# A change to a kernel

A Trainium2 kernel in raw Bass. Each change is traced through the code before it is run; then its result is given, and at the end why.

## The inputs

From the reference program:

~~~python
kernel_name = 'mk_flamingo_gated_d1_seqx_r4_5b9086'
~~~

The reference program's inputs, by name, type and shape:

~~~text
x: float32 [4, 512, 256]
ctx_1024: float32 [4, 512, 256]
g_xattn: float32 [1]
g_ffn: float32 [1]
L0_xattn_Wq: float32 [256, 256]
L0_xattn_bq: float32 [256]
L0_xattn_Wk: float32 [256, 256]
L0_xattn_bk: float32 [256]
L0_xattn_Wv: float32 [256, 256]
L0_xattn_bv: float32 [256]
L0_xattn_Wo: float32 [256, 256]
L0_xattn_bo: float32 [256]
L0_ffn_q_node_w: float32 [15, 256]
L0_ffn_q_node_b: float32 [15]
L0_ffn_q_w1: float32 [16, 256, 64]
L0_ffn_q_b1: float32 [16, 64]
L0_ffn_q_w2: float32 [16, 64, 256]
L0_ffn_q_b2: float32 [16, 256]
L0_ffn_k_node_w: float32 [15, 256]
L0_ffn_k_node_b: float32 [15]
L0_ffn_k_w1: float32 [16, 256, 64]
L0_ffn_k_b1: float32 [16, 64]
L0_ffn_k_w2: float32 [16, 64, 256]
L0_ffn_k_b2: float32 [16, 256]
L0_ffn_v_node_w: float32 [15, 256]
L0_ffn_v_node_b: float32 [15]
L0_ffn_v_w1: float32 [16, 256, 64]
L0_ffn_v_b1: float32 [16, 64]
L0_ffn_v_w2: float32 [16, 64, 256]
L0_ffn_v_b2: float32 [16, 256]
~~~

## The kernel

This version passes the check below. Parts that the changes do not touch are left out, as marked.

~~~python
import concourse.bass as bass
from concourse import mybir
from contextlib import ExitStack
F32 = mybir.dt.float32
BF16 = mybir.dt.bfloat16
I32 = mybir.dt.int32
ALU = mybir.AluOpType
ACT = mybir.ActivationFunctionType
AX = mybir.AxisListType
P = 128
B, S, D = 4, 512, 256
H, HD = 16, 16
TB = S // P
T = B * TB
KT = D // P
HG = 4
NG = H // HG
# ... lines 18 to 20 left out
LEAVES, HID, DEPTH = 16, 64, 4
NODES = LEAVES - 1
SETS = 3
SLOTS = T + LEAVES - 1
NT = SETS * SLOTS
PAIRS = (SLOTS + 1) // 2
NP = SETS * PAIRS
LOADS = T // 2
GXR = 4
YSR = 4
# ... lines 31 to 36 left out
WIDTH = [S - P * j for j in range(TB)]
START = [sum(WIDTH[:j]) for j in range(TB)]
SEEN = sum(WIDTH)
MAX_UNITS = [(0, [0, 1, 2, 3]), (1, [0, 1]), (1, [2, 3])] + [(i, [h]) for i in (2, 3) for h in range(HG)]
EXP_UNITS = [(j, [h]) for j in (0, 1) for h in range(HG)] + [(2, [0, 1]), (2, [2, 3]), (3, [0, 1, 2, 3])]
NU = len(MAX_UNITS)
# ... lines 43 to 50 stand in the diff
NORM_AT = 16
CT_AT, XT_AT, Q_AT, K_AT = 17, 19, 22, 24
V_AT, AOT_AT, O_AT = 7, 11, 13
LN_AT, X2T_AT, NODE_AT = [None, 27, 16, 16], 30, 34
X2T_LATE, NODE_LATE = 0, 2
LN_PER_UNIT = 2
MINUS_AT = [13 - LEAD + 11 * n for n in range(1, 5)]
def build(nc, x, ctxt, g_x, g_f, wq, bq, wk, bk, wv, bv, wo, bo, trees, out):
    xr = x.rearrange("b (t p) d -> b p t d", p=P)
# ... lines 60 to 66 stand in the diff
        def sb(name, shape, dt=F32):
            return stack.enter_context(nc.sbuf_tensor(name, shape, dt))
        def pb(name, shape, dt=F32):
            return stack.enter_context(nc.psum_tensor(name, shape, dt))
        def sem(name):
            return stack.enter_context(nc.semaphore(name))
        X = sb("X", [P, T, D])
        XS = sb("XS", [P, T, D])
        XT = sb("XT", [P, KT, S])
        CT = sb("CT", [P, KT, S])
        WQT = sb("WQT", [P, KT, D])
        WKT = sb("WKT", [P, KT, D])
        WVT = sb("WVT", [P, KT, D])
        WOT = sb("WOT", [P, KT, D])
        NODET = sb("NODET", [P, KT, SETS * NODES])
        B1T = sb("B1T", [2 * HID, SETS * LEAVES])
        Q32 = sb("Q32", [P, 4, S])
        PARTS = sb("PARTS", [P, 4, 3, S], BF16)
        QK = sb("QK", [P, 2, 2, H * S], BF16)
# ... lines 86 to 95 left out
        iota_row = sb("iota_row", [P, P])
        bias = sb("bias", [P, 2, KT])
        bvb = sb("bvb", [P, D])
        bob = sb("bob", [P, D])
# ... lines 100 to 106 left out
        y0 = sb("y0", [P, T])
        nt = sb("nt", [P, 2, T])
        MX = sb("MX", [P, 2, NG, TB, HG])
        MR = sb("MR", [P, 2, TB, HG])
        MP = sb("MP", [P, 2, TB, 3, HG], BF16)
# ... lines 112 to 117 stand in the diff
        pt1 = PT[:, 1, :, :].rearrange("p h s -> p (h s)")
        RAW = [pt0[:, KT * D * n:KT * D * (n + 1)].rearrange("p (a d) -> p a d", a=KT) for n in range(4)]
        RAWN = pt1[0:SETS * NODES, 0:D]
        RAWB1 = pt1[0:SETS * LEAVES, D:D + 2 * HID]
        AOT = AT[:, 0:KT, :]
        AO = AT[:, KT:2 * KT, :].rearrange("p c (t d) -> p (c t) d", d=D)
        W1 = QK[:, 0, :, :].rearrange("p a n -> p (a n)").bitcast(F32)[:, 0:SETS * LEAVES * 2 * HID]
        W2 = [QK[:, 1, 0, :].bitcast(F32), QK[:, 1, 1, :].bitcast(F32), pt0[:, 0:LEAVES * D]]
        used = [0]
        def carve(region, cols, dt=F32):
            words = cols * (2 if dt == BF16 else 4) // 4
            used[0] += words
            part = region[:, used[0] - words:used[0]]
            return part if dt == F32 else part.bitcast(dt)
        vaf = VA[:, :, :, :].rearrange("p a t c -> p (a t c)")
        atf = AT[:, :, :].rearrange("p g s -> p (g s)")
        def va(n, t):
            return VA[:, n, t, 0:H * VW].rearrange("p (h c) -> p h c", c=VW)
# ... lines 136 to 142 stand in the diff
        TOT = carve(vaf, SETS * LEAVES)
        CEND = carve(vaf, SETS * LEAVES)
        BEG = carve(vaf, SETS * LEAVES)
        POSF = carve(vaf, TS)
        ENDS = carve(vaf, SETS * LEAVES)
        LEAFOF = carve(vaf, TS)
        LEAFF = carve(vaf, SETS * SLOTS)
        assert used[0] <= vaf.shape[1] and SLOTS % 2
        used[0] = 0
        RK = carve(atf, TS * LEAVES)
        used[0] = 0
        GX = Q32[:, :, :].rearrange("p c s -> p (c s)").rearrange("p (n k d) -> p n k d", n=GXR, k=2)
        GXS = XT[:, :, :].rearrange("p k s -> p (k s)").rearrange("p (n k a c) -> p n k a c", n=2, k=2, a=2)
        GXT = carve(pt1, T * D)
        W1S = carve(pt1, 2 * 2 * 2 * HID).rearrange("p (n k d) -> p n k d", n=2, k=2)
        HT = carve(pt1, 2 * 2 * P).rearrange("p (n k d) -> p n k d", n=2, k=2)
# ... lines 159 to 161 left out
        LEQ = carve(partsf, SETS * SLOTS * LEAVES, BF16)
        POSY = carve(partsf, TS, I32)
        YS = carve(partsf, YSR * 2 * D).rearrange("p (n k d) -> p n k d", n=YSR, k=2)
        YQ = [region[:, 0:T // 2 * D].rearrange("p (t d) -> p t d", d=D) for region in (vaf, atf)]
        YV = QK[:, 1, 0, :].bitcast(F32).rearrange("p (t d) -> p t d", t=T)
        def y_rows(s, t):
            return (YQ[t // (T // 2)][:, t % (T // 2), :], XS[:, t, :], YV[:, t, :])[s]
# ... lines 169 to 175 left out
        ps_exp = pb("ps_exp", [P, EXP_BANKS, 512])
# ... lines 177 to 184 left out
        x_in = [sem(f"x_in{b}") for b in range(B)]
        c_in = [sem(f"c_in{b}") for b in range(B)]
        w_in = [sem(f"w_in{n}") for n in range(4)]
        small_in = sem("small_in")
        bias_in = sem("bias_in")
        node_in = sem("node_in")
        consts = sem("consts")
        ones_in = sem("ones_in")
        bob_ready = sem("bob_ready")
        xb_ready = sem("xb_ready")
        tanh_done = sem("tanh_done")
        bias_done = sem("bias_done")
        a_full, a_free = sem("a_full"), sem("a_free")
        d_full, d_free = sem("d_full"), sem("d_free")
        xn_ready = sem("xn_ready")
        chain_dve, chain_act, chain_pool = sem("chain_dve"), sem("chain_act"), sem("chain_pool")
        parts_ready = sem("parts_ready")
        parts_dve = sem("parts_dve")
        parts_out = [sem(f"parts_out{n}") for n in range(2)]
        first_out = [sem(f"first_out{n}") for n in range(2)]
        first_in = [sem(f"first_in{n}") for n in range(2)]
        qk_in = [sem(f"qk_in{n}") for n in range(2)]
        max_full, max_free = sem("max_full"), sem("max_free")
        mp_ready = sem("mp_ready")
        mt_in = [sem(f"mt_in{n}") for n in range(2)]
        exp_full, exp_free = sem("exp_full"), sem("exp_free")
# ... lines 211 to 221 stand in the diff
        y_out = [sem(f"y_out{n}") for n in range(YSR)]
        u_in = [[sem(f"u_in{s}{b}") for b in range(B)] for s in range(SETS)]
        ta_full, ta_free, td_full, td_free = (sem(n) for n in ("ta_full", "ta_free", "td_full", "td_free"))
        s_full, s_max, s_exp, p_full, p_free, o_full, out_ready = (
            sem(n) for n in ("s_full", "s_max", "s_exp", "p_full", "p_free", "o_full", "out_ready"))
# ... lines 227 to 235 left out
        for b in range(B):
            ahead = b + 2 if b + 2 < B else None
# ... lines 238 to 270 left out
            return scratch[bank_of[what]]
        def slots(p):
            first = SLOTS * (p // PAIRS) + 2 * (p % PAIRS)
            return [first] if p % PAIRS == PAIRS - 1 else [first, first + 1]
        def turned_at(u):
# ... lines 276 to 284 stand in the diff
        block = stack.enter_context(nc.Block())
        @block.sync
        def _(sp):
            sp.dma_start(X[:, 0:TB, :], xr[0]).then_inc(x_in[0], 16)
            sp.dma_start(CX[0], cr[0]).then_inc(c_in[0], 16)
            for n, w in enumerate((wq, wk, wv, wo)):
                sp.dma_start(RAW[n], w.rearrange("(a p) d -> p a d", p=P)).then_inc(w_in[n], 16)
                if n == 1:
                    sp.dma_start(X[:, TB:2 * TB, :], xr[1]).then_inc(x_in[1], 16)
            sp.dma_start(X[:, 2 * TB:3 * TB, :], xr[2]).then_inc(x_in[2], 16)
            sp.dma_start(X[:, 3 * TB:4 * TB, :], xr[3]).then_inc(x_in[3], 16)
            sp.wait_ge(consts, 3)
            for n in range(2):
                sp.dma_start(QK[ROWS:ROWS_MAX, n, 1, :].rearrange("p (a n) -> p a n", n=P),
                             onesb[0:ROWS_MAX - ROWS, :].unsqueeze(1).to_broadcast([ROWS_MAX - ROWS, H * S // P, P])
                             ).then_inc(ones_in, 16)
            def bounce_out(b):
                for c in range(4):
                    sp.wait_ge(parts_dve if c % 2 else parts_ready, parts_done(b, c))
                    sp.dma_start(parts_dram[b, c // 2, :, P * (c % 2):P * (c % 2 + 1), :].rearrange("n p s -> p n s"),
                                 PARTS[:, c, :, :]).then_inc(parts_out[c // 2] if b else first_out[c % 2], 16)
            def first_bounce_in():
                for m in range(2):
                    sp.wait_ge(first_out[m], 32)
# ... lines 309 to 314 left out
            def bounce_in(b):
                if b >= 2:
                    sp.wait_ge(exp_full, NU * NG * (b - 1))
                for s, used in enumerate((Q_PARTS, K_PARTS)):
                    sp.wait_ge(parts_out[s], 32 * b)
# ... lines 320 to 322 left out
            def load_ctx(b):
                sp.wait_ge(a_full, turn["ct", b - 1, 0] + 1)
                sp.wait_ge(d_full, turn["ct", b - 1, 1] + 1)
                if b == B - 1:
                    sp.wait_ge(parts_ready, parts_done(b - 1))
                    sp.wait_ge(parts_dve, parts_done(b - 1))
                sp.dma_start(CX[b], cr[b]).then_inc(c_in[b], 16)
# ... lines 330 to 335 left out
            for b in range(B):
# ... lines 337 to 339 left out
                    load_ctx(b + 3)
                if b + 2 < B:
                    bounce_in(b + 2)
                if b == B - 2:
                    sp.wait_ge(exp_full, NU * NG * (B - 1))
# ... lines 345 to 377 stand in the diff
            sp.wait_ge(out_done, 16 * T)
        @block.gpsimd
        def _(pool):
            links = 0
            def link(ins):
                nonlocal links
                links += 1
                ins.then_inc(chain_pool, 1)
                pool.wait_ge(chain_pool, links)
            made = 0
            def const(ins):
                nonlocal made
                made += 1
                ins.then_inc(consts, 1)
                pool.wait_ge(consts, made)
            link(nc.gpsimd.memset(ident[:, :], 0.0))
            link(nc.gpsimd.affine_select(out=ident[:, :], in_=ident[:, :], compare_op=ALU.not_equal, fill=1.0,
                                         base=0, pattern=[[-1, P]], channel_multiplier=1))
            const(nc.gpsimd.tensor_copy(identb[:, :], ident[:, :]))
            link(nc.gpsimd.memset(maskb[:, :], 0.0))
            const(nc.gpsimd.affine_select(out=maskb[:, :], in_=maskb[:, :], compare_op=ALU.is_ge, fill=MASKED,
                                          base=0, pattern=[[-1, P]], channel_multiplier=1))
            const(nc.gpsimd.memset(onesb[:, :], 1.0))
            link(nc.gpsimd.memset(maskt[:, :], 0.0))
            const(nc.gpsimd.affine_select(out=maskt[:, :], in_=maskt[:, :], compare_op=ALU.is_ge, fill=MASKED,
                                          base=0, pattern=[[1, P]], channel_multiplier=-1))
            for b in range(2):
                for t in range(TB):
                    nc.gpsimd.memset(va(b, t)[:, :, HD], 1.0)
# ... lines 407 to 412 stand in the diff
                pool.dma_start(dst, src).then_inc(small_in, 16)
            small(gates[:, 0:1], g_x.to_broadcast([P, 1]))
            small(gates[:, 1:2], g_f.to_broadcast([P, 1]))
            small(bvb[:, :], bv.rearrange("(a d) -> a d", a=1).to_broadcast([P, D]))
            for s in range(SETS):
                small(nbb[:, NODES * s:NODES * (s + 1)],
                      trees[s][1].rearrange("(a d) -> a d", a=1).to_broadcast([P, NODES]))
                pool.dma_start(RAWN[NODES * s:NODES * (s + 1), :], trees[s][0]).then_inc(node_in, 16)
                for k in range(2):
                    pool.dma_start(RAWB1[LEAVES * s:LEAVES * (s + 1), HID * k:HID * (k + 1)],
                                   trees[s][3]).then_inc(node_in, 16)
            small(bob[:, :], bo.rearrange("(a d) -> a d", a=1).to_broadcast([P, D]))
# ... lines 425 to 437 left out
            nc.gpsimd.tensor_scalar(bob[:, :], bob[:, :], tg[:, 0:1], None, ALU.mult).then_inc(bob_ready, 1)
            pool.wait_ge(bob_ready, 1)
            for b in range(B):
                pool.wait_ge(xn_ready, XN1_TURN(b))
                xb = X[:, TB * b:TB * (b + 1), :]
# ... lines 443 to 473 stand in the diff
                act.dma_start(bias[:, 0, :], bq.rearrange("(a p) -> p a", p=P)).then_inc(bias_in, 16)
                act.dma_start(bias[:, 1, :], bk.rearrange("(a p) -> p a", p=P)).then_inc(bias_in, 16)
            def evac(what, dst, src, func=ACT.Copy, **kw):
                act.wait_ge(a_full, turn[what] + 1)
                nc.scalar.activation(dst, src, func, **kw).then_inc(a_free, 1)
# ... lines 479 to 515 left out
            def evac_pv(b, hg):
                grp = NG * b + hg
                act.wait_ge(pv_done, TB * (grp + 1))
# ... lines 519 to 542 left out
            for b in range(B):
                for hg in range(NG):
                    grp = NG * b + hg
                    if grp >= 2:
                        act.wait_ge(pv_done, TB * (grp - 1))
                    for u, (j, heads) in enumerate(EXP_UNITS):
                        k = NU * grp + u
                        act.wait_ge(exp_full, k + 1)
# ... lines 551 to 581 left out
            act.wait_ge(leaf_ready, 1)
            for i in range(NP + 1):
                if i in turns:
                    u = turns[i]
                    s, n = divmod(u, LOADS)
                    act.wait_ge(xt_full, u + 1)
                    if s:
                        act.wait_ge(w1_ready, PAIRS * (s - 1) + LOADS + n + 1)
                    nc.scalar.activation(GXT[:, D * (T - 2 - 2 * n):D * (T - 2 * n)], ps_exp[:, u % 2, :], ACT.Copy
# ... lines 591 to 596 stand in the diff
                        act.wait_ge(y_full, r - 1)
                    for k, j in enumerate(slots(r)):
                        half = slice(HID * k, HID * (k + 1))
                        last = nc.scalar.activation(HT[0:HID, r % 2, k, :], ps_max[half, r % 2, 0:P], ACT.Relu,
                                                    bias=B1T[half, bass.ds(leaf[k] + LEAVES * (j // SLOTS), 1)])
                    last.then_inc(ht_free, 1)
            for n in range(T + 1):
                b = n // TB
                if n < T and n % TB == 0:
                    if b:
                        act.wait_ge(s_full, TB * b)
                    for s in range(2):
                        act.wait_ge(ta_full, 2 * b + s + 1)
                        nc.scalar.activation(YT[s][:, 0, :], ps_exp[:, 0, :], ACT.Copy).then_inc(ta_free, 1)
                if n < T:
# ... lines 612 to 614 left out
                    nc.scalar.activation(PR[:, n % 2, :], ps_max[:, n % 2, :], ACT.Exp, bias=negm[:, n % 2:n % 2 + 1],
                                         scale=D ** -0.5, accum_out=esum[:, n % 2:n % 2 + 1]).then_inc(s_exp, 1)
# ... lines 617 to 623 left out
        def _(pe):
            pe.wait_ge(consts, 2)
            def transposes(what, srcs, idn=ident, dt=F32):
                ps = claim(pe, what)
                ps = ps[:, :] if dt == F32 else ps[:, :].bitcast(dt)
                at = 0
# ... lines 630 to 637 left out
            def turn_x(b, halves=range(KT)):
                pe.wait_ge(xn_ready, XN1_TURN(b))
# ... lines 640 to 672 left out
            def max_unit(b, n):
# ... lines 674 to 683 left out
                for a, h in enumerate(heads):
                    nc.tensor.matmul(ps[:, a, :], q_of(b, HG * hg + h, ROWS, P * i, P * (i + 1)),
                                     k_of(b, HG * hg + h, ROWS, 0, w), start=(a == 0), stop=False,
                                     skip_group_check=True)
                nc.tensor.matmul(ps[:, :, P * i:w], identb[:, :], maskb[:, :].unsqueeze(1).to_broadcast([P, len(heads), P]),
                                 start=False, stop=True, skip_group_check=True).then_inc(max_full, 1)
            def exp_unit(b, n):
# ... lines 691 to 700 left out
                for a, h in enumerate(heads):
                    nc.tensor.matmul(ps_exp[:, k % EXP_BANKS, w * a:w * (a + 1)],
                                     k_of(b, HG * hg + h, ROWS_MAX, P * j, P * (j + 1)),
                                     q_of(b, HG * hg + h, ROWS_MAX, P * j, S), start=(a == 0), stop=False,
                                     skip_group_check=True)
                ps = ps_exp[:, k % EXP_BANKS, 0:w * len(heads)].rearrange("p (h s) -> p h s", h=len(heads))
                nc.tensor.matmul(ps[:, :, 0:P], identb[:, :], maskt[:, :].unsqueeze(1).to_broadcast([P, len(heads), P]),
                                 start=False, stop=True, skip_group_check=True).then_inc(exp_full, 1)
            def pv(b, hg, j):
# ... lines 710 to 721 left out
                last.then_inc(pv_done, 1)
# ... lines 723 to 749 left out
            def second_norm_pe(b):
                pe.wait_ge(xn_ready, XN2_TURN(b))
# ... lines 752 to 838 left out
            sel = LV[3].rearrange("p n k -> p (n k)")
            def rank(half):
                ps = ps_exp[:, half, 0:T // 2 * w]
                nc.tensor.matmul(ps, trib[:, :], sel[:, T // 2 * w * half:T // 2 * w * (half + 1)], start=True,
                                 stop=False, skip_group_check=True)
                lo = w if half == 0 else 0
                nc.tensor.matmul(ps[:, lo:T // 2 * w], onesb[:, :],
                                 CUM[:, T // 2 * w * half + lo - w:T // 2 * w * (half + 1) - w], start=False,
                                 stop=True, skip_group_check=True)
            pe.wait_ge(sel_ready, 1)
            pe.wait_ge(exp_free, NU * NG * B)
            rank(0)
            hold(18)
            second_norm_pe(B - 1)
            hold(2)
            node_scores_pe(B - 1)
            pe.wait_ge(sel_ready, 2)
# ... lines 856 to 868 stand in the diff
                        for a in range(2):
                            last = nc.tensor.matmul(ps_exp[:, u % 2, D * (1 - k) + P * a:D * (1 - k) + P * (a + 1)],
                                                    GX[:, u % GXR, k, a:D:2], ident[:, :], start=True, stop=True,
                                                    skip_group_check=True)
                    last.then_inc(xt_full, 1)
# ... lines 874 to 881 stand in the diff
                        pe.wait_ge(ht_free, r - 1)
                    for a in range(2):
                        for k in range(len(slots(r))):
                            last = nc.tensor.matmul(ps_max[HID * k:HID * (k + 1), r % 2, 0:P],
                                                    W1S[:, r % 2, k, HID * a:HID * (a + 1)], GXS[:, r % 2, k, a, :],
                                                    start=(a == 0), stop=(a == 1), skip_group_check=True)
                    last.then_inc(h_full, 1)
                r = i - 2
# ... lines 890 to 896 stand in the diff
                    for k, j in enumerate(slots(r)):
                        last = nc.tensor.matmul(ps_y(r)[:, D * k:D * (k + 1)], HT[:, r % 2, k, :],
                                                W2[j // SLOTS][:, bass.ds(leaf[r][k] * D, D)], start=True,
                                                stop=True, skip_group_check=True)
                    last.then_inc(y_full, 1)
                    del leaf[r]
            for n in range(T + 2):
                b = n // TB
                if n < T and n % TB == 0:
                    for s in range(2):
                        pe.wait_ge(u_in[s][b], 16 * TB)
                    for s in range(2):
                        for k in range(KT):
                            if 2 * b + s:
                                pe.wait_ge((ta_free, td_free)[k], 2 * b + s)
                            for t in range(TB):
                                last = nc.tensor.matmul(ps_exp[:, k, P * t:P * (t + 1)],
# ... lines 914 to 936 left out
                if 0 <= r < T:
                    if r % TB == 0:
                        pe.wait_ge(u_in[2][r // TB], 16 * TB)
# ... lines 940 to 947 left out
        def _(dve):
            links = 0
            def link(ins):
                nonlocal links
                links += 1
                ins.then_inc(chain_dve, 1)
                dve.wait_ge(chain_dve, links)
# ... lines 955 to 982 left out
            def second_norm(b, step):
                if step < LN_STEPS:
                    row_stats(TB * b, TB * (b + 1), step)
                elif step < LN_STEPS + TB:
                    ins = normed(TB * b + step - LN_STEPS)
                    if step == LN_STEPS + TB - 1:
                        ins.then_inc(xn_ready, 1)
            def norm_in(b):
# ... lines 991 to 995 left out
                last.then_inc(xn_ready, 1)
# ... lines 997 to 1002 left out
            def evac_parts(what, c, s):
                dve.wait_ge(d_full, turn[what] + 1)
                link(nc.vector.tensor_scalar(PARTS[:, c, 0, :], ps_d[:, :], bias[:, s, 1:2], None, ALU.add))
                nc.vector.scalar_tensor_tensor(out=Q32[:, c, :], in0=ps_d[:, :], scalar=bias[:, s, 1:2],
                                               in1=PARTS[:, c, 0, :], op0=ALU.add, op1=ALU.subtract).then_inc(d_free, 1)
# ... lines 1008 to 1024 left out
            def evac_v(b, halves=range(2)):
                if b >= 2:
                    dve.wait_ge(pv_done, TB * NG * (b - 1))
# ... lines 1028 to 1034 left out
            def take_max(b, n):
# ... lines 1036 to 1039 left out
                nc.vector.tensor_reduce(MX[:, b % 2, hg, i, heads[0]:heads[-1] + 1],
                                        ps_max[:, k % MAX_BANKS, 0:w * len(heads)].rearrange("p (h s) -> p h s", h=len(heads)),
                                        AX.X, ALU.max).then_inc(max_free, 1)
# ... lines 1043 to 1058 left out
            def normalise(b, hg):
# ... lines 1060 to 1065 left out
                nc.vector.tensor_tensor(
# ... lines 1067 to 1069 left out
                    ALU.mult).then_inc(d_free, 1)
            def evac_aot(b):
                evac(("aot", b, 1), copy(AOT[:, 1, :], ps_d[:, :]))
            def evac_back(b, halves=range(2)):
# ... lines 1074 to 1079 left out
                for u in halves:
# ... lines 1081 to 1083 left out
                    nc.vector.scalar_tensor_tensor(
                        out=pair, in0=ps[:, :].rearrange("p (a s) -> p a s", a=KT), scalar=tg[:, 0:1], in1=pair,
                        op0=ALU.mult, op1=ALU.add).then_inc(free, 1)
# ... lines 1087 to 1102 left out
            nc.vector.tensor_scalar(bias[:, 0, :], bias[:, 0, :], HD ** -0.5, None, ALU.mult).then_inc(bias_done, 1)
# ... lines 1104 to 1134 left out
            def route(first, last, step):
                lo, hi = SETS * first, SETS * last
# ... lines 1137 to 1155 left out
                elif step < ROUTE_STEPS + last - first:
                    t = first + step - ROUTE_STEPS
                    if t == 0:
                        ins = nc.vector.tensor_copy(CUM[:, 0:w], sel[:, 0:w])
                    else:
                        ins = nc.vector.tensor_tensor(CUM[:, w * t:w * (t + 1)], CUM[:, w * (t - 1):w * t],
                                                      sel[:, w * t:w * (t + 1)], ALU.add)
                    if t == last - 1:
                        ins.then_inc(sel_ready, 1)
                        if last < T:
                            dve.wait_ge(sel_ready, 1)
# ... lines 1167 to 1219 left out
            for step in range(1, LN_STEPS + TB):
                second_norm(B - 1, step)
            evac(("x2t", B - 1, 1), copy(XT[:, 1, :], ps_d[:, :]))
            evac_scores(B - 1)
            for step in range(ROUTE_STEPS + TB):
                route(T - TB, T, step)
            def fin_row(r):
                dve.wait_ge(o_full, r + 1)
                nc.vector.scalar_tensor_tensor(out=X[:, r, :], in0=ps_y(r)[:, 0:D], scalar=rd[:, r % 2, 1:2],
                                               in1=X[:, r, :], op0=ALU.mult, op1=ALU.add).then_inc(out_ready, 1)
            dve.wait_ge(rank_full, 1)
            link(nc.vector.tensor_copy(TOT, ps_exp[:, 2, 0:w]))
            for s in range(SETS):
                lo, hi = LEAVES * s, LEAVES * (s + 1)
                last = nc.vector.tensor_tensor_scan(CEND[:, lo:hi], ONE16, TOT[:, lo:hi], 0.0, ALU.mult, ALU.add)
# ... lines 1235 to 1243 stand in the diff
                    last = nc.vector.scalar_tensor_tensor(
                        out=rank4[:, at, lo:hi, :], in0=first.unsqueeze(1).to_broadcast([P, T // 2, hi - lo, LEAVES]),
# ... lines 1246 to 1278 stand in the diff
                                             max_val=min(LEAVES - 1, j % SLOTS)) for j in slots(i)]
            leaf = leaves_of(0)
            for i in range(NP + 2):
                if i < NP:
                    s, n = divmod(i, PAIRS)
                    if i >= 2:
                        dve.wait_ge(h_full, i - 1)
                    for k in range(len(slots(i))):
                        nc.vector.tensor_copy(W1S[:, i % 2, k, :],
                                              W1[:, bass.ds(leaf[k] * (2 * HID) + LEAVES * 2 * HID * s, 2 * HID)])
                    dve.wait_ge(xt_free, LOADS * s + min(n, LOADS - 1) + 1)
                    for k in range(len(slots(i))):
                        last = nc.vector.tensor_copy(
# ... lines 1292 to 1297 stand in the diff
                if r >= 0:
                    n = len(slots(r))
                    dve.wait_ge(y_full, r + 1)
                    if r >= YSR:
                        dve.wait_ge(y_out[r % YSR], 16 * (r // YSR))
                    nc.vector.tensor_copy(YS[:, r % YSR, 0:n, :].rearrange("p k d -> p (k d)"),
                                          ps_y(r)[:, 0:n * D]).then_inc(y_free, 1)
            for n in range(T + 2):
                b = n // TB
                if n < T and n % TB == 0:
                    if b:
                        dve.wait_ge(s_full, TB * b)
                    for s in range(2):
                        dve.wait_ge(td_full, 2 * b + s + 1)
                        nc.vector.tensor_copy(YT[s][:, 1, :], ps_exp[:, 1, :]).then_inc(td_free, 1)
                if n < T:
                    dve.wait_ge(s_full, n + 1)
                    link(nc.vector.tensor_reduce(m2[:, n % 2:n % 2 + 1], ps_max[:, n % 2, :], AX.X, ALU.max))
                    nc.vector.tensor_scalar(negm[:, n % 2:n % 2 + 1], m2[:, n % 2:n % 2 + 1], -(D ** -0.5), None,
                                            ALU.mult).then_inc(s_max, 1)
# ... lines 1318 to 1328 left out
def XN2_TURN(b):
    return [5, 6, 7, 8][b]
# ... lines 1331 to 1333 left out
def kernel(**inputs):
# ... lines 1335 to 1340 left out
    for name in _INS:
        a = _np.ascontiguousarray(inputs[name])
        arrays[f"in_{name}_dram"] = a
        args.append(nc.dram_tensor(f"in_{name}_dram", a.shape, _mybir.dt.from_np(a.dtype), kind="ExternalInput").ap())
    out = nc.dram_tensor("out_dram", (B, S, D), _mybir.dt.float32, kind="ExternalOutput").ap()
    trees = [args[12 + 6 * s:18 + 6 * s] for s in range(SETS)]
# ... lines 1347 to 1349 left out
~~~

## The check

Each version is built for the chip and then run in the instruction-level simulator with its race detector on. The run must end, and the outputs must be finite and agree with the reference within bounds. A version can fail by a data race, a semaphore race, a deadlock, NaN or inf, wrong values, a read of memory that it has not written, or a refusal by the build. The simulator fills memory that was never written with NaN and refuses most reads of bytes that still belong to an earlier tile.

## Change 1, to the kernel above

~~~diff
--- before.py
+++ after.py
@@ -43,8 +43,8 @@
 assert NU == len(EXP_UNITS)
 MAX_BANKS, EXP_BANKS = 2, 3
 PV_LAG = 3
-LOAD_LEAD = 3
 WARM = {0: 10, 1: 6}
+ROWS_AT = [8, 21]
 LEAD = 20
 LN_STEPS = 17
 ROUTE_STEPS = 9
@@ -60,7 +60,7 @@
     cr = ctxt.rearrange("b (t p) d -> b p t d", p=P)
     outr = out.rearrange("b (t p) d -> b p t d", p=P)
     parts_dram = nc.dram_tensor("parts_dram", (B, 2, 3, D, S), BF16, kind="Internal").ap()
-    xs_dram = [nc.dram_tensor(f"xs_dram{s}", (B * S, D), F32, kind="Internal").ap() for s in range(SETS)]
+    xs_dram = nc.dram_tensor("xs_dram", (B * S, D), F32, kind="Internal").ap()
     ys_dram = [nc.dram_tensor(f"ys_dram{s}", (SLOTS * P, D), F32, kind="Internal").ap() for s in range(SETS)]
     stack = ExitStack()
     with stack:
@@ -112,6 +112,16 @@
         MT = sb("MT", [3 * HG, 2, S], BF16)
         SC = sb("SC", [P, T, SETS * NODES])
         POSI = sb("POSI", [P, T * SETS], I32)
+        DIGIT = sb("DIGIT", [P, T * SETS], I32)
+        LOW = sb("LOW", [P, T * SETS])
+        SEL = sb("SEL", [P, T * SETS, LEAVES], BF16)
+        IS_LOW = CT[:, :, :].rearrange("p k s -> p (k s)").bitcast(BF16).rearrange("p (t n) -> p t n", n=P)
+        wkf = WKT[:, :, :].rearrange("p k d -> p (k d)").bitcast(BF16)
+        IS_TILE = wkf[:, 0:T * T].rearrange("p (t n) -> p t n", n=T)
+        ID = wkf[:, T * T:3 * T * T].rearrange("p (t a n) -> p t a n", a=2, n=T)
+        ROW = sb("ROW", [P, SETS, T], I32)
+        lane = sb("lane", [P, 1])
+        LANE = sb("LANE", [P, T])
         LEAFI = MX[:, :, :, :, :].rearrange("p n g t h -> p (n g t h)").bitcast(I32)[:, 0:NT]
         CX = [XS[:, TB * (B - 1):TB * B, :]] * (B - 1) + [Q32[:, 0:2, :].rearrange("p c (t d) -> p (c t) d", d=D)]
         pt0 = PT[:, 0, :, :].rearrange("p h s -> p (h s)")
@@ -136,7 +146,7 @@
         TS = T * SETS
         q32f = Q32[:, :, :].rearrange("p c s -> p (c s)")
         GO = carve(q32f, TS * NODES, BF16).rearrange("p (n k) -> p n k", k=NODES)
-        LV = [carve(q32f, TS * 2 ** d, BF16).rearrange("p (n k) -> p n k", k=2 ** d) for d in (1, 2, 3, 4)]
+        LV = [carve(q32f, TS * 2 ** d, BF16).rearrange("p (n k) -> p n k", k=2 ** d) for d in (1, 2, 3)] + [SEL[:, :, :]]
         CUM = carve(q32f, TS * LEAVES, BF16)
         used[0] = 0
         ONE16 = carve(vaf, LEAVES)
@@ -211,11 +221,12 @@
         pv_done = sem("pv_done")
         ot_ready = sem("ot_ready")
         out_done = sem("out_done")
-        xs_out = [sem(f"xs_out{s}") for s in range(SETS)]
+        xs_out = sem("xs_out")
         w1_in = sem("w1_in")
         w2_in = [sem(f"w2_in{n}") for n in range(SETS)]
-        sel_ready, rank_full, pos_ready, leaf_ready, pos_y_ready = (
-            sem(n) for n in ("sel_ready", "rank_full", "pos_ready", "leaf_ready", "pos_y_ready"))
+        sel_ready, rank_full, id_ready, row_full, row_ready, leaf_ready, pos_y_ready = (
+            sem(n) for n in ("sel_ready", "rank_full", "id_ready", "row_full", "row_ready", "leaf_ready",
+                             "pos_y_ready"))
         gx_in = [sem(f"gx_in{n}") for n in range(GXR)]
         xt_full, xt_free, h_full, w1_ready, ht_free, y_full, y_free = (
             sem(n) for n in ("xt_full", "xt_free", "h_full", "w1_ready", "ht_free", "y_full", "y_free"))
@@ -276,9 +287,6 @@
             s, n = divmod(u, LOADS)
             return n if s == 0 else PAIRS * (s - 1) + LOADS + 5 + n
         turns = {turned_at(u): u for u in range(SETS * LOADS)}
-        loads = {}
-        for u in range(SETS * LOADS):
-            loads.setdefault(max(0, turned_at(u) - LOAD_LEAD), []).append(u)
         def rows(p):
             first = 2 * P * (p % PAIRS)
             return slice(first, first + P * len(slots(p)))
@@ -345,33 +353,35 @@
                     for s in range(SETS):
                         sp.dma_start(W1[:, LEAVES * 2 * HID * s:LEAVES * 2 * HID * (s + 1)].rearrange("p (l n) -> p l n", l=LEAVES),
                                      trees[s][2].rearrange("l (p j) h -> p l (j h)", j=2)).then_inc(w1_in, 16)
-            for s in range(SETS):
-                if s == 0:
-                    sp.wait_ge(exp_full, NU * NG * B)
-                if s == 2:
-                    sp.wait_ge(pv_done, TB * NG * B)
-                sp.dma_start(W2[s][0:HID, :].rearrange("p (l d) -> p l d", l=LEAVES),
-                             trees[s][4].rearrange("l h d -> h l d")).then_inc(w2_in[s], 16)
-                sp.dma_start(W2[s][HID + 1:P, :].rearrange("p (l d) -> p l d", l=LEAVES),
-                             trees[s][4][:, 1:HID, :].rearrange("l h d -> h l d")).then_inc(w2_in[s], 16)
+            def store_normed(b):
+                sp.wait_ge(xn_ready, XN2_TURN(b))
+                sp.dma_start(xs_dram[S * b:S * (b + 1), :].rearrange("(t p) d -> p t d", p=P),
+                             XS[:, TB * b:TB * (b + 1), :]).then_inc(xs_out, 16)
+            def w2_leaves(s, lo, hi):
+                cols = slice(D * lo, D * hi)
+                sp.dma_start(W2[s][0:HID, cols].rearrange("p (l d) -> p l d", d=D),
+                             trees[s][4][lo:hi].rearrange("l h d -> h l d")).then_inc(w2_in[s], 16)
+                sp.dma_start(W2[s][HID + 1:P, cols].rearrange("p (l d) -> p l d", d=D),
+                             trees[s][4][lo:hi, 1:HID, :].rearrange("l h d -> h l d")).then_inc(w2_in[s], 16)
+            def w2_bias(s):
                 sp.dma_start(W2[s][HID:HID + 1, :], trees[s][5].rearrange("(a l) d -> a (l d)", a=1)).then_inc(w2_in[s], 16)
-            for i in range(NP + GXR + 1):
-                for u in loads.get(i, []):
-                    s, n = divmod(u, LOADS)
-                    if u == 0:
-                        sp.wait_ge(pos_y_ready, 1)
-                    sp.wait_ge(xs_out[s], 16 * T)
-                    if u >= GXR:
-                        sp.wait_ge(xt_full, u - GXR + 1)
-                    sp.dma_start(GX[:, u % GXR, :, :],
-                                 xs_dram[s][2 * P * n:2 * P * (n + 1), :].rearrange("(k p) d -> p k d", p=P)
-                                 ).then_inc(gx_in[u % GXR], 16)
-                r = i - GXR - 1
-                if r >= 0:
-                    n = len(slots(r))
-                    sp.wait_ge(y_free, r + 1)
-                    sp.dma_start(ys_dram[r // PAIRS][rows(r), :].rearrange("(k p) d -> p k d", p=P),
-                                 YS[:, r % YSR, 0:n, :]).then_inc(y_out[r % YSR], 16)
+            for b in range(B - 1):
+                store_normed(b)
+            sp.wait_ge(exp_full, NU * NG * B)
+            w2_bias(0)
+            w2_leaves(0, 0, LEAVES)
+            store_normed(B - 1)
+            w2_bias(1)
+            w2_leaves(1, 0, LEAVES)
+            sp.wait_ge(pv_done, TB * NG * B)
+            w2_bias(2)
+            for r in range(NP):
+                n = len(slots(r))
+                sp.wait_ge(y_free, r + 1)
+                sp.dma_start(ys_dram[r // PAIRS][rows(r), :].rearrange("(k p) d -> p k d", p=P),
+                             YS[:, r % YSR, 0:n, :]).then_inc(y_out[r % YSR], 16)
+                if r < LEAVES:
+                    w2_leaves(2, r, r + 1)
             for n in range(T):
                 sp.wait_ge(out_ready, n + 1)
                 sp.dma_start(outr[n // TB, :, n % TB, :], X[:, n, :]).then_inc(out_done, 16)
@@ -407,6 +417,8 @@
                 link(nc.gpsimd.memset(VA[:, b, :, H * VW:VROW], 0.0))
             link(nc.gpsimd.affine_select(out=trib[:, :], in_=onesb[:, :], compare_op=ALU.is_gt, fill=0.0,
                                     base=0, pattern=[[1, P]], channel_multiplier=-1))
+            link(nc.gpsimd.iota(lane[:, :], pattern=[[0, 1]], base=0, channel_multiplier=1,
+                                allow_small_or_imprecise_dtypes=True))
             const(nc.gpsimd.iota(iota_row[:, :], pattern=[[1, P]], base=0, channel_multiplier=0,
                            allow_small_or_imprecise_dtypes=True))
             def small(dst, src):
@@ -443,31 +455,43 @@
                 nc.gpsimd.tensor_tensor(xb, xb, bob[:, :].unsqueeze(1).to_broadcast([P, TB, D]), ALU.add).then_inc(xb_ready, 1)
                 if b + 2 < B:
                     split(b + 2)
-            pool.wait_ge(xn_ready, XN2_TURN(B - 1))
-            for s in range(SETS):
-                pool.wait_ge(pos_ready, 1 if s == 0 else 2)
+            def gather_x(u):
+                s, n = divmod(u, LOADS)
+                if n == 0:
+                    pool.wait_ge(row_ready, s + 1)
+                if u >= GXR:
+                    pool.wait_ge(xt_full, u - GXR + 1)
+                for k in range(2):
+                    nc.gpsimd.indirect_dma_start(
+                        out=GX[:, u % GXR, k, :], out_offset=None, in_=xs_dram[:, :],
+                        in_offset=bass.IndirectOffsetOnAxis(ap=ROW[:, s, 2 * n + k:2 * n + k + 1], axis=0)).then_inc(
+                            gx_in[u % GXR], 16)
+            def gather_y(s, t):
+                c = t * SETS + s
+                if t == 0:
+                    if s == 0:
+                        pool.wait_ge(pos_y_ready, 1)
+                    for n in range(YSR):
+                        pool.wait_ge(y_out[n], 16 * len(range(n, PAIRS * (s + 1), YSR)))
+                if s < SETS - 1:
+                    pool.wait_ge(y_full, min(PAIRS * (s + 1) + 4 + t, NP - 1))
+                nc.gpsimd.indirect_dma_start(
+                    out=y_rows(s, t), out_offset=None, in_=ys_dram[s][:, :],
+                    in_offset=bass.IndirectOffsetOnAxis(ap=POSY[:, c:c + 1], axis=0)).then_inc(
+                        u_in[s][t // TB], 16)
+            pool.wait_ge(xs_out, 16 * B)
+            for u in range(2 * LOADS):
+                gather_x(u)
+            for t in range(2):
+                gather_y(0, t)
+            for n in range(LOADS):
+                gather_x(2 * LOADS + n)
+                gather_y(0, 2 + n)
+            for t in range(2 + LOADS, T):
+                gather_y(0, t)
+            for s in range(1, SETS):
                 for t in range(T):
-                    c = t * SETS + s
-                    if s:
-                        ahead = t // 2 - 2 if s == 1 else 10 + 3 * t // 4
-                        if ahead > 0:
-                            pool.wait_ge(h_full, ahead)
-                    nc.gpsimd.indirect_dma_start(
-                        out=xs_dram[s][:, :], out_offset=bass.IndirectOffsetOnAxis(ap=POSI[:, c:c + 1], axis=0),
-                        in_=XS[:, t, :], in_offset=None).then_inc(xs_out[s], 16)
-            for s in range(SETS):
-                if s == 0:
-                    pool.wait_ge(pos_y_ready, 1)
-                for n in range(YSR):
-                    pool.wait_ge(y_out[n], 16 * len(range(n, PAIRS * (s + 1), YSR)))
-                for t in range(T):
-                    c = t * SETS + s
-                    if s < SETS - 1:
-                        pool.wait_ge(y_full, min(PAIRS * (s + 1) + 4 + t, NP - 1))
-                    nc.gpsimd.indirect_dma_start(
-                        out=y_rows(s, t), out_offset=None, in_=ys_dram[s][:, :],
-                        in_offset=bass.IndirectOffsetOnAxis(ap=POSY[:, c:c + 1], axis=0)).then_inc(
-                            u_in[s][t // TB], 16)
+                    gather_y(s, t)
         @block.scalar
         def _(act):
             with nc.allow_non_contiguous_dma(reason="three vectors of 256 elements"):
@@ -591,6 +615,8 @@
                                          ).then_inc(xt_free, 1)
                 r = i - 1
                 if r >= 0:
+                    if r == PAIRS:
+                        act.wait_ge(leaf_ready, SETS)
                     leaf = [nc.scalar.value_load(LEAFI[0:1, j:j + 1], min_val=0, max_val=LEAVES - 1) for j in slots(r)]
                     act.wait_ge(h_full, r + 1)
                     if r >= 2:
@@ -856,13 +882,21 @@
             rank(1)
             nc.tensor.matmul(ps_exp[:, 2, 0:w], onesb[:, :], CUM[:, w * (T - 1):w * T], start=True,
                              stop=True).then_inc(rank_full, 1)
+            def row_numbers(s):
+                pe.wait_ge(id_ready, s + 1)
+                for t in range(T):
+                    last = nc.tensor.matmul(ps_exp[:, 2, 64:64 + 2 * T], IS_LOW[:, t, :],
+                                            ID[:, t, :, :].rearrange("p a n -> p (a n)"), start=(t == 0),
+                                            stop=(t == T - 1), skip_group_check=True)
+                last.then_inc(row_full, 1)
+            row_numbers(0)
             pe.wait_ge(w1_in, 48)
             pe.wait_ge(leaf_ready, 1)
             leaf = {}
             for i in range(NP + 2):
                 if i in turns:
                     u = turns[i]
-                    pe.wait_ge(gx_in[u % GXR], 16 * (u // GXR + 1))
+                    pe.wait_ge(gx_in[u % GXR], 32 * (u // GXR + 1))
                     if u >= 2:
                         pe.wait_ge(xt_free, u - 1)
                     for k in range(2):
@@ -874,8 +908,12 @@
                 for _ in range(WARM.get(i, 0)):
                     nc.tensor.matmul(ps_pv[:, :], identb[:, :], onesb[:, :].unsqueeze(1).to_broadcast([P, TB, P]),
                                      start=True, stop=True)
+                if i in ROWS_AT:
+                    row_numbers(ROWS_AT.index(i) + 1)
                 r = i - 1
                 if 0 <= r < NP:
+                    if r == PAIRS:
+                        pe.wait_ge(leaf_ready, SETS)
                     leaf[r] = [nc.tensor.value_load(LEAFI[0:1, j:j + 1], min_val=0, max_val=LEAVES - 1) for j in slots(r)]
                     pe.wait_ge(w1_ready, r + 1)
                     if r >= 2:
@@ -890,7 +928,7 @@
                 if 0 <= r < NP:
                     for s in range(SETS):
                         if SLOTS * s in slots(r):
-                            pe.wait_ge(w2_in[s], 48)
+                            pe.wait_ge(w2_in[s], 16 * (2 * LEAVES + 1 if s == 2 else 3))
                     pe.wait_ge(ht_free, r + 1)
                     if r >= 2:
                         pe.wait_ge(y_free, r - 1)
@@ -1235,9 +1273,10 @@
             link(last)
             link(nc.vector.tensor_tensor(BEG, CEND, TOT, ALU.subtract))
             rank4 = RK.rearrange("p (t s k) -> p t s k", t=T, s=SETS)
-            sel4 = LV[3].rearrange("p (t s) k -> p t s k", s=SETS)
-            posf, posi = (v.rearrange("p (t s) -> p t s", s=SETS) for v in (POSF, POSI[:, :]))
-            for lo, hi in ((0, 1), (1, SETS)):
+            sel4 = SEL[:, :, :].rearrange("p (t s) k -> p t s k", s=SETS)
+            posf, posi, digit, low = (v.rearrange("p (t s) -> p t s", s=SETS)
+                                      for v in (POSF, POSI[:, :], DIGIT[:, :], LOW[:, :]))
+            def add_first(lo, hi):
                 first = BEG.rearrange("p (s k) -> p s k", s=SETS)[:, lo:hi, :]
                 for half in range(2):
                     at = slice(T // 2 * half, T // 2 * (half + 1))
@@ -1246,33 +1285,92 @@
                         scalar=1.0, op0=ALU.mult, op1=ALU.add,
                         in1=ps_exp[:, half, 0:T // 2 * w].rearrange("p (t s k) -> p t s k", t=T // 2, s=SETS)[:, :, lo:hi, :])
                 link(last)
-                link(nc.vector.tensor_tensor(rank4[:, :, lo:hi, :], rank4[:, :, lo:hi, :], sel4[:, :, lo:hi, :], ALU.mult))
-                link(nc.vector.tensor_reduce(posf[:, :, lo:hi], rank4[:, :, lo:hi, :], AX.X, ALU.add))
-                nc.vector.tensor_copy(posi[:, :, lo:hi], posf[:, :, lo:hi]).then_inc(pos_ready, 1)
+            def position(lo, hi, step):
+                if step == 0:
+                    link(nc.vector.tensor_tensor(rank4[:, :, lo:hi, :], rank4[:, :, lo:hi, :], sel4[:, :, lo:hi, :],
+                                                 ALU.mult))
+                elif step == 1:
+                    link(nc.vector.tensor_reduce(posf[:, :, lo:hi], rank4[:, :, lo:hi, :], AX.X, ALU.add))
+                elif step == 2:
+                    link(nc.vector.tensor_copy(posi[:, :, lo:hi], posf[:, :, lo:hi]))
+                    link(nc.vector.tensor_scalar(digit[:, :, lo:hi], posi[:, :, lo:hi], 7, None, ALU.arith_shift_right))
+                    link(nc.vector.scalar_tensor_tensor(out=low[:, :, lo:hi], in0=digit[:, :, lo:hi], scalar=-float(P),
+                                                        in1=posf[:, :, lo:hi], op0=ALU.mult, op1=ALU.add))
+            def one_hot(s, step):
+                tile_row = iota_row[:, 0:T].unsqueeze(1).to_broadcast([P, T, T])
+                if step == 0:
+                    link(nc.vector.tensor_tensor(IS_TILE[:, :, :], digit[:, :, s].unsqueeze(2).to_broadcast([P, T, T]),
+                                                 tile_row, ALU.is_equal))
+                    nc.vector.tensor_scalar(ID[:, :, 0, :], IS_TILE[:, :, :], lane[:, 0:1], None, ALU.mult)
+                    link(nc.vector.scalar_tensor_tensor(
+                        out=ID[:, :, 1, :], in0=iota_row[:, 0:T].unsqueeze(2).to_broadcast([P, T, T]), scalar=float(P),
+                        in1=IS_TILE[:, :, :], op0=ALU.mult, op1=ALU.mult))
+                else:
+                    at = slice(T // 4 * (step - 1), T // 4 * step)
+                    ins = nc.vector.tensor_tensor(
+                        IS_LOW[:, at, :], low[:, at, s].unsqueeze(2).to_broadcast([P, T // 4, P]),
+                        iota_row[:, :].unsqueeze(1).to_broadcast([P, T // 4, P]), ALU.is_equal)
+                    if step == 4:
+                        ins.then_inc(id_ready, 1)
+            def row_list(s):
+                dve.wait_ge(row_full, s + 1)
+                link(nc.vector.tensor_copy(LANE[:, :], ps_exp[:, 2, 64:64 + T]))
+                nc.vector.scalar_tensor_tensor(out=ROW[:, s, :], in0=ps_exp[:, 2, 64 + T:64 + 2 * T], scalar=1.0,
+                                               in1=LANE[:, :], op0=ALU.mult, op1=ALU.add).then_inc(row_ready, 1)
             leaf_row = iota_row[:, 0:LEAVES]
+            leq = LEQ.rearrange("p (s n k) -> p s n k", s=SETS, n=SLOTS)
+            def leaf_list(s, step):
+                at = slice(SLOTS * s, SLOTS * (s + 1))
+                if step == 0:
+                    link(nc.vector.tensor_tensor(
+                        leq[:, s], ENDS[:, LEAVES * s:LEAVES * (s + 1)].unsqueeze(1).to_broadcast([P, SLOTS, LEAVES]),
+                        iota_row[:, 0:SLOTS].unsqueeze(2).to_broadcast([P, SLOTS, LEAVES]), ALU.is_le))
+                elif step == 1:
+                    link(nc.vector.tensor_reduce(LEAFF[:, at], leq[:, s], AX.X, ALU.add))
+                else:
+                    nc.vector.scalar_tensor_tensor(out=LEAFI[:, at], in0=iota_row[:, 0:SLOTS], scalar=1.0 - T,
+                                                   in1=LEAFF[:, at], op0=ALU.add, op1=ALU.max).then_inc(leaf_ready, 1)
+                    dve.wait_ge(leaf_ready, s + 1)
+            def slot_positions(step):
+                if step == 0:
+                    link(nc.vector.tensor_tensor(RK.rearrange("p (n k) -> p n k", k=LEAVES), SEL[:, :, :],
+                                                 leaf_row.unsqueeze(1).to_broadcast([P, TS, LEAVES]), ALU.mult))
+                elif step == 1:
+                    link(nc.vector.tensor_reduce(LEAFOF, RK.rearrange("p (n k) -> p n k", k=LEAVES), AX.X, ALU.add))
+                else:
+                    nc.vector.scalar_tensor_tensor(out=POSY, in0=LEAFOF, scalar=float(P), in1=POSF, op0=ALU.mult,
+                                                   op1=ALU.add).then_inc(pos_y_ready, 1)
+            def lists(i):
+                if i < 3:
+                    position(1, SETS, i)
+                elif i < 8:
+                    one_hot(1, i - 3)
+                elif i == 9:
+                    row_list(1)
+                elif 10 <= i < 13:
+                    leaf_list(1, i - 10)
+                    leaf_list(2, i - 10)
+                elif 13 <= i < 16:
+                    slot_positions(i - 13)
+                elif 16 <= i < 21:
+                    one_hot(2, i - 16)
+                elif i == 22:
+                    row_list(2)
+            add_first(0, 1)
+            for step in range(3):
+                position(0, 1, step)
+            for step in range(5):
+                one_hot(0, step)
+            add_first(1, SETS)
             link(nc.vector.tensor_scalar(LEAFOF[:, 0:LEAVES], leaf_row, 1.0 / P, None, ALU.add))
             for s in range(SETS):
                 lo, hi = LEAVES * s, LEAVES * (s + 1)
                 last = nc.vector.scalar_tensor_tensor(out=ENDS[:, lo:hi], in0=CEND[:, lo:hi], scalar=1.0 / P,
                                                       in1=LEAFOF[:, 0:LEAVES], op0=ALU.mult, op1=ALU.add)
             link(last)
-            leq = LEQ.rearrange("p (s n k) -> p s n k", s=SETS, n=SLOTS)
-            for s in range(SETS):
-                last = nc.vector.tensor_tensor(
-                    leq[:, s], ENDS[:, LEAVES * s:LEAVES * (s + 1)].unsqueeze(1).to_broadcast([P, SLOTS, LEAVES]),
-                    iota_row[:, 0:SLOTS].unsqueeze(2).to_broadcast([P, SLOTS, LEAVES]), ALU.is_le)
-            link(last)
-            link(nc.vector.tensor_reduce(LEAFF, LEQ.rearrange("p (n k) -> p n k", k=LEAVES), AX.X, ALU.add))
-            nc.vector.scalar_tensor_tensor(
-                out=LEAFI.rearrange("p (s n) -> p s n", s=SETS),
-                in0=iota_row[:, 0:SLOTS].unsqueeze(1).to_broadcast([P, SETS, SLOTS]), scalar=1.0 - T,
-                in1=LEAFF.rearrange("p (s n) -> p s n", s=SETS), op0=ALU.add, op1=ALU.max).then_inc(leaf_ready, 1)
-            link(nc.vector.tensor_tensor(RK.rearrange("p (n k) -> p n k", k=LEAVES), LV[3],
-                                         leaf_row.unsqueeze(1).to_broadcast([P, TS, LEAVES]), ALU.mult))
-            link(nc.vector.tensor_reduce(LEAFOF, RK.rearrange("p (n k) -> p n k", k=LEAVES), AX.X, ALU.add))
-            nc.vector.scalar_tensor_tensor(out=POSY, in0=LEAFOF, scalar=float(P), in1=POSF, op0=ALU.mult,
-                                           op1=ALU.add).then_inc(pos_y_ready, 1)
-            dve.wait_ge(leaf_ready, 1)
+            row_list(0)
+            for step in range(3):
+                leaf_list(0, step)
             dve.wait_ge(w1_in, 48)
             def leaves_of(i):
                 return [nc.vector.value_load(LEAFI[0:1, j:j + 1], min_val=max(0, j % SLOTS - T + 1),
@@ -1292,6 +1390,7 @@
                             GXS[:, i % 2, k, :, :].rearrange("p a c -> p (a c)"),
                             GXT[:, bass.ds(leaf[k] * D + D * (T - 1 - 2 * n - k), D)])
                     last.then_inc(w1_ready, 1)
+                    lists(i)
                     if i + 1 < NP:
                         leaf = leaves_of(i + 1)
                 r = i - 2
~~~

### Trace

1. Hunks in order.
 - `LOAD_LEAD` goes and `ROWS_AT = [8, 21]` arrives.
 - One `xs_dram` in token order replaces three sorted copies.
 - New SBUF: DIGIT, LOW, SEL, ROW, lane, LANE. New views: IS_LOW on CT, IS_TILE and ID on WKT.
 - `LV[3]` moves from Q32 to SEL.
 - `xs_out` is one semaphore; `pos_ready` goes; `id_ready`, `row_full`, `row_ready` are new.
 - Sync: normed stores, W2 loads split by leaf, no GX loads.
 - Pool: an iota into lane, gathers into GX instead of scatters.
 - ACT and PE: a `leaf_ready` wait at `r == PAIRS`. PE: `row_numbers` in ps_exp bank 2, `gx_in` by 32, `w2_in[2]` by 528.
 - DVE: positions and lists cut into steps inside the pair loop.

2. Constants: T=16, SLOTS=31, PAIRS=16, NP=48, LOADS=8, TS=48. `turned_at` gives 0..7, 13..20, 29..36. CT holds 1024 words, so 2048 bf16 = 16×128: IS_LOW fits. WKT holds 1024 bf16; IS_TILE takes 256 and ID 512, so 768 fit. Growth is 192+192+1536+192+64+4 bytes, about 2.2 KB. The total cannot be formed, since PT, VA, AT and others are left out.

3. Arithmetic of the permutation. A position such as 300 gives digit 300>>7 = 2 and low 300−256 = 44. `IS_LOW[p,t,m]` is 1 where low equals m; `ID[p,t,0,n]` is lane where digit equals n, and `ID[p,t,1,n]` is 128·t there. The matmul sums over p and t, so out[44, 2] receives the lane and out[44, 16+2] receives 128·t. Could bf16 round these? Lanes end at 127 and 128·15 = 1920 has four significant bits, so both are exact. `ROW[:, s, n]` is their sum, and `store_normed` writes row S·b+128·t+p, the same numbering. `gather_x` takes column `2 * n + k`, as the old block `(k p)` did.

4. Operands. The shift reads int32 and writes int32 with 7; the Trainium skill's raw-bit section treats shifts on the 32-bit lane as exact. `low` mixes int32 and fp32 inputs, which the engine converts. `row_list` reads one PSUM tensor per instruction; the second adds LANE from SBUF after a `link`. The row matmul has bf16 operands on both sides and an fp32 output of 32 columns in one bank. `lane` is linked on Pool before the `const` of iota_row, and iota_row sits later in the same chain.

5. Bank 2 of ps_exp. TOT in columns 0:48 is read by `link(nc.vector.tensor_copy(TOT, ...))`. Row matmuls write 64:96 of the same bank. Can they collide with that read? `pe.wait_ge(id_ready, 1)` is met only by DVE after `one_hot(0, 4)`, long after the linked copy. `start=(t == 0)` clears bits of the bank, and nothing else accumulates there. For set 1, id_ready 2 follows `row_list(0)`; for set 2 it follows `row_list(1)`. `ps_y` is defined in left-out lines, so its bank cannot be confirmed.

6. Banks 0 and 1: `add_first(1, SETS)` now runs while PE may go on. PE runs `row_numbers(0)` only in bank 2, then stops at `leaf_ready` 1, which comes after `add_first(1, SETS)` and `row_list(0)`. Transposes into banks 0 and 1 come later, so the reads are finished.

7. Reuse of IS_LOW and ID. `one_hot(1)` runs at i=3..7, after `row_list(0)` waited for row_full 1. `one_hot(2)` runs at i=16..20, after `row_list(1)` at i=9 waited for row_full 2. The first write into CT and WKT follows `dve.wait_ge(rank_full, 1)`, which PE raises after its projections.

8. Does the interleave stop? PE at i=8 wants id_ready 2, given by DVE at i=7. DVE i=7 needs h_full 6 and xt_free 8; PE turns u=7 at its own i=7. DVE i=9 wants row_full 2 and h_full 8, both from PE i=8. PE i=21 wants id_ready 3 from DVE i=20, which needs h_full 19, from PE i=19. DVE i=22 takes row_full 3 from PE i=21. Every edge points to an earlier trip.

9. Pool queue. u=0..3 need row_ready 1. u=4 needs xt_full 1, u=8 row_ready 2 from DVE i=9, u=15 xt_full 12 from PE i=16. PE first wants u=8 at i=13. Then `gather_y(0, 0)` wants pos_y_ready (DVE i=15), y_out 64 each and y_full 20 (PE i=21); `gather_y(0, 1)` wants 21 (i=22). `gather_x(16)` wants row_ready 3 and xt_full 13 (i=17). Middle: `gather_x(20)` follows y_full 25 (i=26) and is used at i=33. Last: `gather_x(23)` follows y_full 28 (i=29) and is used at i=36. No cycle.

10. Counts. Two gathers per slot give 32 per round: `32 * (u // GXR + 1)`. The next round waits for xt_full, which follows the PE wait, so rounds cannot mix. `w2_in[2]` gets one bias and 16·2 leaf loads, 33·16 = 528. Leaves 0..15 go out after y_free 1..16, while PE first needs them at r=32, so sync is well ahead. Sets 0 and 1 keep three loads, 48. `xs_out` is waited at 64, all four stores.

11. GX on Q32 against older readers. Formerly pos_y_ready guarded LV[3], read late by the slot positions. SEL is now outside Q32, and CUM's last reader is the matmul that raises rank_full. `row_ready` 1 comes after it, so the gather overwrites only dead data.

12. The gathers that overwrite vaf, atf and XS. vaf holds ENDS (last read i=10), LEAFF (i=12), POSF and LEAFOF (i=15); atf holds RK (i=14). `gather_y(0, 0)` waits pos_y_ready, raised by the last of these. `one_hot(2)` at 16..20 uses LOW and DIGIT, which are their own buffers. XS is overwritten by set 1 after `xs_out` 64, and the tile 12..15 rows are stored only after xn_ready 8.

13. LEAFI. Set 0 is written before the loop. `leaf_list(1)` and `(2)` end at i=12 with leaf_ready 3. DVE first loads set 1's leaf at i=15; ACT and PE wait for `SETS` at r=16, whose first slot is 31. All three readers are covered.

14. Sync order. `store_normed(0..2)` wait xn_ready 5..7 after the bounce and W1 loads, so batch 3 has its input. W2[2] in pt0 waits `pv_done`. The removed scatter's wait for xn_ready has its successor in `store_normed`.

15. Weighing: no fault is found. The riskiest new access is the one-hot rewrite of CT and WKT while PE reads them, closed by `dve.wait_ge(row_full, s + 1)`; next is the gather into GX, closed by `row_ready`. What remains open is the unseen bank of `ps_y` and the space total. The forecast is that the version passes.

Verdict before the run: it passes the check (chance of passing: 82 in 100).

### Result

The version passed the check. It also gave the right result on a Trainium2 chip.

## Why change 1 passed

A near version failed with a semaphore race:

~~~text
SemaphoreRace: PE (I-5425) waits for semaphore $161 gx_in0 >= 16, which can be met by Pool (I-489) (incremented it to 16) and also by Pool (I-492) (incremented it to 32): on hardware the wait may pass after either.
~~~

From that version to this one:

~~~diff
--- before.py
+++ after.py
@@ -897,5 +897,5 @@
                 if i in turns:
                     u = turns[i]
-                    pe.wait_ge(gx_in[u % GXR], 16 * (u // GXR + 1))
+                    pe.wait_ge(gx_in[u % GXR], 32 * (u // GXR + 1))
                     if u >= 2:
                         pe.wait_ge(xt_free, u - 1)
~~~

The easiest break is the count on `gx_in`. Before, sync filled a GX slot with one DMA, so `16 * (u // GXR + 1)` was the full total. Now `gather_x` issues one indirect DMA for each `k` in `range(2)`, and both increment `gx_in[u % GXR]` by 16. The line that keeps it right is `pe.wait_ge(gx_in[u % GXR], 32 * (u // GXR + 1))`: for u=0 the wait is 32, met only when both gathers are in; for u=4 it is 64.

Rounds cannot mix, because `pool.wait_ge(xt_full, u - GXR + 1)` holds u=4 until PE has passed its wait for u=0 and read the slot.

The near version differs in that wait alone. Its message names PE waiting for gx_in0 at 16, which Pool I-489 or I-492 can meet; these are likely the k=0 and k=1 gathers of u=0.

The message reflects the checker's rule: an increment that a wait did not count must be ordered after the wait or after the increments that the wait counted, and the second gather of a slot is ordered after neither. The Trainium skill's DMA page gives the chip's ground: a completion counts 16 over engines that finish independently, and two DMAs in flight on one semaphore can fill a partial count before either has fully landed. The near version on a chip: not run.

The trace in hindsight. The forecast was right. Step 10 decided it: two gathers give 32 per round, and the `xt_full` wait separates the rounds, which is what the near version's message turns on. Step 15 nevertheless ranked the one-hot rewrite as riskiest; that risk is real and closed by `row_full`.

A false step. Step 8: "Every edge points to an earlier trip". DVE at i=7 waits for `xt_free` 8, which comes from the turn PE and ACT do at i=7, and DVE at i waits for `y_full` i−1, raised by PE at the same i. These edges stay within the trip and still close no cycle. Step 4 also overstates its source: the raw-bit section calls logical shifts exact, while the kernel uses `ALU.arith_shift_right`; that this shift gives the right digit is borne out by the result.

Steps 5 and 7 rested in part on left-out lines (`ps_y`, the projections). The result settles these and the space total in step 2.

To carry over. When one DMA into a ring slot becomes several on the same semaphore, recount every wait on it to the slot's full total, and check that the next round's DMAs are held until the reader has passed that wait.
